# A change to a kernel

A Trainium2 kernel in raw Bass. Each change is traced through the code before it is run; then its result is given, and at the end why.

## The kernel

This version passes the check below. Parts that the changes do not touch are left out, as marked.

~~~python
from contextlib import ExitStack
import concourse.bass as bass
from concourse import mybir
F32 = mybir.dt.float32
F32R = mybir.dt.float32r
F16 = mybir.dt.float16
BF16 = mybir.dt.bfloat16
F8 = mybir.dt.float8e4
I32 = mybir.dt.int32
ALU = mybir.AluOpType
ACT = mybir.ActivationFunctionType
AX_X = mybir.AxisListType.X
P = 128
B, T, D = 8, 256, 512
KT = D // P
# ... lines 16 to 25 left out
def bcast(ap, dim, n):
    u = ap.unsqueeze(dim)
    shape = list(u.shape)
    shape[dim] = n
    return u.to_broadcast(shape)
# ... lines 31 to 37 left out
def prepare(nc, ctx, ident, neg_half, x, W_b, W_a, conv_w, dt_bias, A_log, norm_weight):
    sh = Shared()
    def keep(name, shape, dt):
        return ctx.enter_context(nc.sbuf_tensor(name, shape, dt))
# ... lines 42 to 55 left out
    with ExitStack() as st:
        def sb(name, shape, dt):
            return st.enter_context(nc.sbuf_tensor(name, shape, dt))
        def ps(name, shape, dt):
            return st.enter_context(nc.psum_tensor(name, shape, dt))
        def sem(name):
            return st.enter_context(nc.semaphore(name))
# ... lines 63 to 89 left out
        ps_t = [ps(f"ps_t{i}", [P, D], F32) for i in range(2)]
# ... lines 91 to 325 left out
def delta_rule(nc, sh, W_qkv, W_z, out_t):
    with ExitStack() as st:
        def sb(name, shape, dt):
            return st.enter_context(nc.sbuf_tensor(name, shape, dt))
        def sem(name):
            return st.enter_context(nc.semaphore(name))
# ... lines 332 to 400 left out
        r_split, diag_done, rk_ps, k_done = sem("r_split"), sem("diag_done"), sem("rk_ps"), sem("k_done")
        z_th_done, z_mul, z_done = sem("z_th_done"), sem("z_mul"), sem("z_done")
        gate_done = sem("gate_done")
        def two(name):
            return [sem(f"{name}{s}") for s in S]
# ... lines 406 to 448 left out
        with nc.Block() as block:
# ... lines 450 to 480 left out
            def _(pe):
                def project(n, g, p, first, last):
                    tok = bass.ds(N2 * p, N2)
                    for part in range(first, last):
                        j, k = part // KT, part % KT
                        if k == 0:
                            pe.wait_ge(w_lo_done, TILES * g + j + 1)
                            if j < 2:
                                pe.wait_ge(decay_done[j], n + 1)
                            elif j < 4:
                                pe.wait_ge(out_done[j - 2], n + 1)
                            else:
                                pe.wait_ge(proj_ev, TILES * n + j - 1)
                        cols = slice(P * j, P * j + P)
                        out = proj[j % 2][:, :]
                        pe.matmul(out, w_lo[:, k, cols], sh.xn_hi[:, k, tok], start=(k == 0), stop=False)
                        pe.matmul(out, w_hi[:, k, cols], sh.xn_lo[:, k, tok], start=False, stop=False)
                        product = pe.matmul(out, w_hi[:, k, cols], sh.xn_hi[:, k, tok], start=False, stop=(k == KT - 1))
                        if k == KT - 1:
                            product.then_inc(proj_ps, 1)
                def decay_sums(n):
                    pe.wait_ge(k_done, n + FIRST)
# ... lines 503 to 509 left out
                def scores(n):
                    pe.wait_ge(k_done, n + FIRST)
# ... lines 512 to 680 left out
            def _(act):
                def tile_copy(n, j):
# ... lines 683 to 691 left out
                    else:
                        act.wait_ge(z_done, n + 1 + FIRST)
                        act.activation(z_raw[:, j - 4, :], src, ACT.Copy).then_inc(proj_ev, 1)
                def split(g, j):
                    act.wait_ge(w_in[j % 2], 16 * (TILES // 2 * g + j // 2 + 1))
                    act.activation(w_hi[:, :, P * j:P * j + P], w_raw[j % 2][:, :, :], ACT.Copy).then_inc(w_hi_done, 1)
# ... lines 698 to 705 left out
                def step(n, project, next_g):
# ... lines 707 to 714 left out
                    for s in S:
                        act.wait_ge(kk_done[s], n + 1)
                        act.activation(kk_off[s][:, :], bank_a[s][:, 1, :], ACT.Copy).then_inc(kk_off_done[s], 1)
                    for s in S:
                        act.wait_ge(qk_done[s], n + 1)
                        act.activation(qk_off[s][:, :], bank_b[s][:, 1, :], ACT.Copy).then_inc(qk_off_done[s], 1)
                    if project:
                        tile_copy(n, 0)
                    for s in S:
                        act.wait_ge(t0_ps[s], n + 1)
                        act.activation(inv[s][:, :, :].rearrange("p (a h) c -> p a (h c)", a=2),
                                       bank_b[s][:, 0:2, :].bitcast(F16), ACT.Copy).then_inc(t_done[s], 1)
                    for s in S:
                        act.wait_ge(v_ps[s], n + 1)
                        act.activation(v_r[s][:, :, :], bank_a[s][:, 0:2, :], ACT.Copy)
                        act.activation(v[s][:, :, :], bank_a[s][:, :, :], ACT.Copy).then_inc(v_done[s], 1)
                    if project:
                        tile_copy(n, 1)
                    for l in range(LEVELS):
                        for s in S:
                            if l < LEVELS - 1:
                                act.wait_ge(t_ps[s], (LEVELS - 1) * n + l + 1)
                                act.activation(inv[s][:, :, :], bank_b[s][:, :, :], ACT.Copy).then_inc(t_done[s], 1)
                        for s in S:
                            act.wait_ge(x_ps[s], LEVELS * n + l + 1)
                            if l < LEVELS - 1:
                                act.activation(inv_t[s][:, :, :], bank_a[s][:, :, :], ACT.Copy).then_inc(x_done[s], 1)
                            else:
                                act.activation(inv_r[s][:, :, :], bank_a[s][:, :, :], ACT.Copy).then_inc(x_done[s], 1)
# ... lines 744 to 752 left out
                    def w_copy(k):
                        for s in S:
                            act.wait_ge(w_ps[s], 4 * n + 2 * k + 1)
                            act.activation(w[s][:, 2 * k:2 * k + 2, :], bank_c[s][:, 0:2, :],
                                           ACT.Copy).then_inc(w0_done[s], 1)
# ... lines 758 to 764 left out
                    for s in S:
                        act.wait_ge(v2_done[s], n + 1)
                        act.activation(v_r[s][:, :, :], v[s][:, 2:4, :], ACT.Copy).then_inc(vr_done[s], 1)
# ... lines 768 to 777 left out
                    for s in S:
                        act.wait_ge(o_ps[s], 2 * n + 1)
                        act.activation(o[s][:, 0:2, :], bank_a[s][:, 0:2, :], ACT.Copy).then_inc(o0_done[s], 1)
# ... lines 781 to 792 left out
            def _(dve):
# ... lines 794 to 807 left out
                def split(j, count):
                    dve.wait_ge(w_hi_done, count)
                    cols = slice(P * j, P * j + P)
                    dve.tensor_tensor(w_lo[:, :, cols], w_raw[j % 2][:, :, :], w_hi[:, :, cols].bitcast(F32),
                                      ALU.subtract).then_inc(w_lo_done, 1)
# ... lines 813 to 817 left out
                def variances(n):
                    for s in S:
                        dve.wait_ge(oss_done[s], n + 1)
                        dve.wait_ge(gate_done, 4 * n + 1)
                        dve.tensor_tensor(o_var[s][:, :].rearrange("p (k e) -> p k e", k=2),
                                          o_ss[s][:, :].rearrange("p (k e) -> p k e", k=2),
                                          bcast(q_last[:, 1, 2 * s:2 * s + 2], 2, 2), ALU.mult).then_inc(ovar[s], 1)
# ... lines 825 to 846 left out
                def step(n, project, next_g):
# ... lines 848 to 859 left out
                    def start(s):
                        dve.wait_ge(level_done[s], LEVELS * n + 1)
                        dve.tensor_tensor(inv_t[s][:, :, :], ident4, a_level[s][:, 0, :, :],
                                          ALU.subtract).then_inc(x0_done[s], 1)
# ... lines 864 to 882 left out
                    for l in range(LEVELS):
                        for s in S:
                            dve.wait_ge(r_ps[s], LEVELS * n + l + 1)
                            dve.tensor_tensor(i_less_r[s][:, :, :], ident4, bank_c[s][:, :, :],
                                              ALU.subtract).then_inc(r_done[s], 1)
# ... lines 888 to 902 left out
                    def take_residual(k):
                        for s in S:
                            dve.wait_ge(aw_ps[s], 2 * n + k + 1)
                            dve.tensor_tensor(resid[s][:, 0:2, :], v[s][:, 2 * k:2 * k + 2, :], bank_b[s][:, 0:2, :],
                                              ALU.subtract).then_inc(res_done[s], 1)
# ... lines 908 to 941 left out
                    if project:
                        dve.wait_ge(rk_ps, n + 1 + FIRST)
                        dve.wait_ge(silu_done, 3 * n + 3)
                        dve.tensor_tensor(k_unit[:, :], qkv[:, 1, :], proj[0][:, :], ALU.mult).then_inc(k_done, 1)
# ... lines 946 to 952 left out
                    for s in S:
                        dve.wait_ge(o_ps[s], 2 * n + 2)
                        dve.wait_ge(off_done[s], n + 1)
                        dve.tensor_tensor(o[s][:, 2:4, :], bank_c[s][:, 0:2, :], o_off[s][:, :, :],
                                          ALU.subtract).then_inc(o1_done[s], 1)
# ... lines 958 to 977 left out
            def _(pool):
                def normalise(n):
# ... lines 980 to 982 left out
                    for s in S:
                        pool.wait_ge(opow[s], n + 1)
                        pool.tensor_tensor(o_scale[s][:, :].rearrange("p (k e) -> p k e", k=2),
                                           o_pow[s][:, :].rearrange("p (k e) -> p k e", k=2),
                                           bcast(q_last[:, 0, 2 * s:2 * s + 2], 2, 2), ALU.mult).then_inc(oscale[s], 1)
# ... lines 988 to 997 left out
                def step(n, project):
# ... lines 999 to 1012 left out
                    if project:
# ... lines 1014 to 1023 left out
                        pool.tensor_tensor(r_lo[:, :], r_norm[:, 4:8], r_hi[:, :].bitcast(F32), ALU.subtract).then_inc(r_split, 1)
# ... lines 1025 to 1036 left out
def attend(nc, ident, neg_half, x, ctx_in, out_t, W_out, Wc, bc, w_gate, w_up, w_down, x2_dram, xq_dram, wq_dram):
    HEADS, GROUPS, HD = 16, 4, 32
    PER = HEADS // GROUPS
    SCALE = float(HD) ** -0.5
    KO = HV
    KE = KO // 2
    U = range(2)
    E = range(2)
    QB = 32
# ... lines 1046 to 1049 left out
    with ExitStack() as st:
        def sb(name, shape, dt):
            return st.enter_context(nc.sbuf_tensor(name, shape, dt))
        def sem(name):
            return st.enter_context(nc.semaphore(name))
        def two(name):
            return [sem(f"{name}{u}") for u in U]
        wo_hi = sb("wo_hi", [P, KO, D], F32R)
        wo_lo = sb("wo_lo", [P, KO, D], F32R)
        wc_hi = sb("wc_hi", [P, KT, D], F32R)
        wc_lo = sb("wc_lo", [P, KT, D], F32R)
        bc_row = sb("bc_row", [P, D], F32)
# ... lines 1062 to 1068 stand in the diff
        x_in = [sb(f"x_in{u}", [P, D], F32) for u in U]
        x1 = [sb(f"x1_{u}", [P, D], F32) for u in U]
# ... lines 1071 to 1077 stand in the diff
        rstd = [sb(f"rstd1_{u}", [P, 1], F32) for u in U]
        neg_max = [sb(f"neg_max{u}", [P, PER], F32) for u in U]
        shift = [sb(f"shift{u}", [P, PER], F32) for u in U]
        sums = [sb(f"sums{u}", [P, PER], F32) for u in U]
        r_sums = [sb(f"r_sums{u}", [P, PER], F32) for u in U]
        probs = [sb(f"probs{u}", [P, PER, T], F32) for u in U]
        probs_t = [sb(f"probs_t{u}", [P, 2, PER, P], F32) for u in U]
        mix_hi = [sb(f"mix_hi{u}", [P, KT, P], F32R) for u in U]
        mix_lo = [sb(f"mix_lo{u}", [P, KT, P], F32R) for u in U]
        q_stats = [sb(f"q_stats{u}", [P, 6], F32) for u in U]
# ... lines 1088 to 1094 stand in the diff
        wq_raw = [sb(f"wq_raw{i}", [P, D], F32) for i in range(RAW)]
        wq_y = [sb(f"wq_y{i}", [P, D], F32) for i in range(2)]
        wq_step = sb("wq_step", [P, D], F32)
        wq_t = sb("wq_t", [P, D], F32)
        wq_q = [sb(f"wq_q{i}", [P, D], BF16) for i in range(2)]
# ... lines 1100 to 1106 stand in the diff
        ps_s = [[st.enter_context(nc.psum_tensor(f"ps_s{u}{i}", [P, 2 * T], F32)) for i in range(2)] for u in U]
        ps_v = [st.enter_context(nc.psum_tensor(f"ps_v{u}", [P, KT, P], F32)) for u in U]
        ps_y = st.enter_context(nc.psum_tensor("ps_y", [P, D], F32))
        ps_t = st.enter_context(nc.psum_tensor("ps_c", [P, D], F32))
        wo_in = [sem(f"wo_in{i}") for i in range(4)]
# ... lines 1112 to 1123 stand in the diff
                                                                two("pt0_done"), two("pt1_done"), two("pv_ps"))
        mhi_done, mlo_done, c_ps, x2_done, x2_dma = (two("mhi_done"), two("mlo_done"), two("c_ps"), two("x2_done"),
                                                     two("x2_dma"))
        q_var_done, q_rstd_done, xm_done, x_blocks, xy_done, x8_done, xq_done, xq_dma = (
            two("q_var_done"), two("q_rstd_done"), two("xm_done"), two("x_blocks"), two("xy_done"), two("x8_done"),
            two("xq_done"), two("xq_dma"))
        wq_in, wq_dma = [sem(f"wq_in{i}") for i in range(RAW)], two("wq_dma")
        wq_blocks, wq_scaled, wq_steps, wq_round, wq_done = (sem("wq_blocks"), sem("wq_scaled"), sem("wq_steps"),
                                                             sem("wq_round"), sem("wq_done"))
        def by_block(ap):
            return ap.rearrange("p (n q) -> p n q", q=QB)
        def last_tile(b, c, u):
            return (b, c, 0) if u else (b, c - 1, 1) if c else (b - 1, GROUPS - 1, 1)
        o_by_batch = out_t.rearrange("n s d c -> (n s) d c")[4:, :, :].rearrange("(g b) d (e t) -> b e d g t", b=B, e=2)
        with nc.Block() as block:
            @block.sync
            def _(sp):
# ... lines 1141 to 1149 left out
                def load_context(b):
                    sp.wait_ge(rep_done, b)
                    sp.dma_start(ctx_k[:, :, :], ctx_in[bass.ds(b, 1), :, :].rearrange("a (k t) c -> t (a k) c", t=P)
                                 ).then_inc(ctx_k_in, 16)
                def load_values(b):
                    for u in U:
                        sp.wait_ge(pv_ps[u], GROUPS * b)
                    sp.dma_start(ctx_v[:, :, :], ctx_in[bass.ds(b, 1), :, :].rearrange("a (k t) c -> t (a k) c", t=P)
                                 ).then_inc(ctx_v_in, 16)
                def load_chunk(b, i):
# ... lines 1160 to 1162 left out
                    if i < 4:
                        rows = (w_gate, w_up)[i // 2].rearrange("(n p) d -> n p d", p=P)
# ... lines 1165 to 1174 left out
                def store_tokens(b, u):
                    sp.wait_ge(x2_done[u], b + 1)
                    sp.dma_start(x2_dram[bass.ds(2 * b + u, 1), :, :].rearrange("a p d -> (a p) d"),
                                 x2[u][:, :]).then_inc(x2_dma[u], 16)
# ... lines 1179 to 1227 left out
                for u in U:
                    sp.dma_start(wc_raw[u], Wc.rearrange("(u o p) c -> u p o c", p=P, o=2)[u]).then_inc(wc_in, 16)
                sp.dma_start(bc_row[:, :], bc.partition_broadcast(P)).then_inc(wc_in, 16)
# ... lines 1231 to 1258 left out
            def _(pe):
                PIECES = 4 * KE // 2
                def project(b, first, last):
                    for piece in range(first, last):
                        u, e, i = piece // KE, piece // (KE // 2) % 2, piece % (KE // 2)
                        if isinstance(b, int) and b == 0 and e == 0:
                            pe.wait_ge(wo_lo_done, 2 * i + 2)
                        if i == 0:
                            pe.wait_ge(o_lo_done[e], 2 * b + u + 1)
                            if e == 0:
                                pe.wait_ge(x1_done[1 - u], b + u)
                        for g in (2 * i, 2 * i + 1):
                            k = 2 * g + e
                            begin, end = e == 0 and g == 0, e == 1 and g == KE - 1
                            pe.matmul(ps_y[:, :], o_lo[e][:, g, :], wo_hi[:, k, :], start=begin, stop=False)
                            pe.matmul(ps_y[:, :], o_hi[e][:, g, :], wo_lo[:, k, :], start=False, stop=False)
                            product = pe.matmul(ps_y[:, :], o_hi[e][:, g, :], wo_hi[:, k, :], start=False, stop=end)
                        if i == KE // 2 - 1:
                            product.then_inc(y_ps[u] if e else o_used, 1)
                def queries(b, u):
                    pe.wait_ge(xn_done[u], b + 1)
                    pe.wait_ge(*((q_done[0], b + 1) if u else (k_done, 2 * b + 1)))
                    for c in range(KT):
                        last = pe.transpose(ps_t[:, P * c:P * c + P], xn[u][:, P * c:P * c + P], ident[:, :])
                    last.then_inc(t_ps[u], 1)
                def keys(b, half):
                    if half == 0:
                        pe.wait_ge(rep_done, b + 1)
                        pe.wait_ge(x2_done[1], max(b - 1, 0) if isinstance(b, int) else b - 1)
                    else:
                        pe.wait_ge(q_done[1], b + 1)
                    for i in range(2):
                        for k in range(2):
                            rows = k_rep[:, k, 2 * half + i, :, :].rearrange("p j d -> p (j d)")
                            last = pe.transpose(ps_t[:, T * i + P * k:T * i + P * k + P], rows, ident[:, :])
                    last.then_inc(k_ps, 1)
                def scores(b, c, u):
                    if c in (0, 2):
                        pe.wait_ge(k_done, 2 * b + 1 + c // 2)
                    if c == 0:
# ... lines 1299 to 1308 stand in the diff
                        for j in range(PER):
                            last = pe.transpose(ps_s[u][k][:, P * j:P * j + P], probs[u][:, j, P * k:P * k + P], ident[:, :])
                    last.then_inc(pt_ps[u], 1)
                def mix(b, c, u):
                    if c == 0:
                        pe.wait_ge(mlo_done[u], b)
                        pe.wait_ge(ctx_v_in, 16 * (b + 1))
                    for k in range(2):
                        pe.wait_ge((pt0_done, pt1_done)[k][u], GROUPS * b + c + 1)
                        for j in range(PER):
                            last = pe.matmul(ps_v[u][HD * j:HD * j + HD, c, :], ctx_v[:, k, HD * c:HD * c + HD],
                                             probs_t[u][:, k, j, :], start=(k == 0), stop=(k == 1))
                    last.then_inc(pv_ps[u], 1)
                def combine(b, u):
# ... lines 1323 to 1325 left out
                    if u == 0:
                        pe.wait_ge(k_done, min(2 * b + 4, 2 * B) if isinstance(b, int) else 2 * b + 4)
                    else:
                        pe.wait_ge(x2_done[0], b + 1)
                    for k in range(KT):
                        pe.matmul(ps_t[:, :], mix_lo[u][:, k, :], wc_hi[:, k, :], start=(k == 0), stop=False)
                        pe.matmul(ps_t[:, :], mix_hi[u][:, k, :], wc_lo[:, k, :], start=False, stop=False)
                        last = pe.matmul(ps_t[:, :], mix_hi[u][:, k, :], wc_hi[:, k, :], start=False, stop=(k == KT - 1))
                    last.then_inc(c_ps[u], 1)
# ... lines 1335 to 1340 stand in the diff
                            if (c, u) == (0, 0):
                                if before:
# ... lines 1343 to 1356 stand in the diff
                                if (c, u) == (0, 0):
                                    keys(b, 1)
                                if (c, u) in ((0, 1), (1, 0)):
                                    combine(b - 1, c)
                            if after:
                                if (c, u) == (2, 0):
                                    keys(b + 1, 0)
                                if (c, u) == (3, 0):
                                    queries(b + 1, 0)
                project(0, 0, PIECES // 2)
                pe.wait_ge(wc_in, 48)
                for o in range(KT):
                    if o >= 1:
                        pe.wait_ge(wc_t_done, o)
                    for c in range(KT):
                        last = pe.transpose(ps_t[:, P * c:P * c + P], wc_raw[o // 2][:, o % 2, P * c:P * c + P], ident[:, :])
# ... lines 1373 to 1379 stand in the diff
                keys(0, 1)
                step(0, False, True, True)
# ... lines 1382 to 1386 left out
                turn_probs(B - 1, GROUPS - 1, 1)
                mix(B - 1, GROUPS - 1, 1)
# ... lines 1389 to 1391 left out
            def _(act):
                def split(b, u, e):
                    act.wait_ge(o_in[e], 16 * (2 * b + u + 1))
                    act.wait_ge(*((y_ps[1 - u], b + u) if e else (o_used, 2 * b + u)))
                    act.activation(o_hi[e][:, :, :], o_raw[e][:, :, :], ACT.Copy).then_inc(o_hi_done[e], 1)
                def repeat_keys(b):
                    act.wait_ge(ctx_k_in, 16 * (b + 1))
                    act.wait_ge(k_ps, 2 * b)
                    for k in range(2):
                        last = act.activation(k_rep[:, k, :, :, :],
                                              bcast(ctx_k[:, k, :].rearrange("p (c d) -> p c d", c=GROUPS), 2, PER), ACT.Copy)
                    last.then_inc(rep_done, 1)
# ... lines 1404 to 1420 stand in the diff
                    for j in range(PER):
                        last = act.activation(probs[u][:, j, :], ps_s[u][j // 2][:, T * (j % 2):T * (j % 2) + T], ACT.Exp,
                                              bias=shift[u][:, j:j + 1], scale=SCALE, accum_out=sums[u][:, j:j + 1])
                    last.then_inc(exp_done[u], 1)
                def normalise(b, c, u):
                    act.wait_ge(rs_done[u], GROUPS * b + c + 1)
                    for j in range(PER):
                        last = act.activation(probs[u][:, j, :], probs[u][:, j, :], ACT.Copy, scale=r_sums[u][:, j:j + 1])
                    last.then_inc(norm_done[u], 1)
                def turned(b, c, u):
                    act.wait_ge(pt_ps[u], GROUPS * b + c + 1)
                    act.wait_ge(pv_ps[u], GROUPS * b + c)
                    act.activation(probs_t[u][:, 0, :, :].rearrange("p j s -> p (j s)"), ps_s[u][0][:, :],
                                   ACT.Copy).then_inc(pt0_done[u], 1)
                def mixed(b, u):
                    act.wait_ge(pv_ps[u], GROUPS * (b + 1))
                    act.wait_ge(c_ps[u], b)
                    act.activation(mix_hi[u][:, :, :], ps_v[u][:, :, :], ACT.Copy).then_inc(mhi_done[u], 1)
# ... lines 1439 to 1466 left out
                for i in range(WP):
                    act.wait_ge(wo_in[i % 4], 16 * (i // 4 + 1))
                    act.activation(wo_hi[:, 2 * i:2 * i + 2, :], wo_raw[i % 4], ACT.Copy).then_inc(wo_hi_done, 1)
# ... lines 1470 to 1474 left out
                for o in range(KT):
# ... lines 1476 to 1480 left out
                    act.activation(turned_rows, ps_t[:, :].rearrange("p (k t) -> p k t", k=KT), ACT.Copy).then_inc(wc_t_done, 1)
                    act.wait_ge(wc_t_done, o + 1)
                    act.activation(wc_hi[:, :, cols], turned_rows, ACT.Copy).then_inc(wc_hi_done, 1)
# ... lines 1484 to 1497 left out
                turned(B - 1, GROUPS - 1, 1)
# ... lines 1499 to 1501 left out
            def _(dve):
                def split(b, u, e):
# ... lines 1504 to 1509 stand in the diff
                    dve.wait_ge(x1b_done[u], b)
                    dve.tensor_tensor(x1[u][:, :], x_in[u][:, :], ps_y[:, :], ALU.add).then_inc(x1_done[u], 1)
# ... lines 1512 to 1523 left out
                def maxima(b, c, u):
                    dve.wait_ge(s_ps[u], GROUPS * b + c + 1)
# ... lines 1526 to 1529 left out
                    dve.wait_ge(max_done[u], GROUPS * b + c + 1)
                    dve.wait_ge(exp_done[u], GROUPS * b + c)
                    dve.tensor_scalar(shift[u][:, :], neg_max[u][:, :], SCALE, None, ALU.mult).then_inc(shift_done[u], 1)
                def reciprocals(b, c, u):
                    dve.wait_ge(exp_done[u], GROUPS * b + c + 1)
                    dve.wait_ge(norm_done[u], GROUPS * b + c)
                    dve.reciprocal(r_sums[u][:, :], sums[u][:, :]).then_inc(rs_done[u], 1)
                def turned(b, c, u):
                    dve.wait_ge(pt_ps[u], GROUPS * b + c + 1)
                    dve.wait_ge(pv_ps[u], GROUPS * b + c)
                    dve.tensor_copy(probs_t[u][:, 1, :, :].rearrange("p j s -> p (j s)"),
                                    ps_s[u][1][:, :]).then_inc(pt1_done[u], 1)
                def mixed(b, u):
                    dve.wait_ge(mhi_done[u], b + 1)
                    dve.tensor_tensor(mix_lo[u][:, :, :], ps_v[u][:, :, :], mix_hi[u][:, :, :].bitcast(F32),
                                      ALU.subtract).then_inc(mlo_done[u], 1)
                def finish(b, u):
# ... lines 1547 to 1549 left out
                    dve.tensor_tensor(x2[u][:, :], ps_t[:, :], x1b[u][:, :], ALU.add).then_inc(x2_done[u], 1)
                def token_variance(b, u):
                    dve.wait_ge(x2_done[u], b + 1)
                    dve.bn_stats(q_stats[u][:, :], x2[u][:, :])
                    dve.drain()
                    dve.bn_aggr(q_moments[u][:, :], q_stats[u][:, :])
                    dve.drain()
                    dve.tensor_scalar(q_var[u][:, :], q_moments[u][:, 1:2], LN_EPS, None, ALU.add).then_inc(q_var_done[u], 1)
# ... lines 1558 to 1569 stand in the diff
                        dve.tensor_scalar(x_pow[u][:, :].bitcast(I32), x_max[u][:, :].bitcast(I32), EXP, None,
                                          ALU.bitwise_and).then_inc(x_blocks[u], 1)
                    for u in U:
# ... lines 1573 to 1575 left out
                                          ALU.mult).then_inc(x_blocks[u], 1)
                    for u in U:
                        dve.wait_ge(x_blocks[u], 4 * b + 3)
# ... lines 1579 to 1587 stand in the diff
                    rounds = not scales or not isinstance(b, int) or 6 * b + i > 0
                    if scales:
                        n = CHUNKS * b + i
                        raw = wq_raw[i % RAW]
                        dve.wait_ge(wq_in[i % RAW], 16 * (CHUNKS // RAW * b + i // RAW + 1))
                        dve.tensor_reduce(wq_max[:, :], by_block(raw[:, :]), AX_X, ALU.max,
# ... lines 1594 to 1622 left out
                def step(b, before, after, further):
                    for c in range(GROUPS):
                        for u in U:
                            if before and (c, u) in ((1, 0), (1, 1)):
# ... lines 1627 to 1635 stand in the diff
                                split(b + 1, 1, u)
                            if after and (c, u) == (3, 1):
                                layernorm(b + 1, 1)
# ... lines 1639 to 1644 stand in the diff
                                chunk(b, (0, 1, 2, None, 3, None, 4, 5)[2 * c + u])
                            if after and (c, u) == (2, 0):
                                layernorm(b + 1, 0)
                            if before:
                                if (c, u) == (1, 1):
                                    for tile in U:
                                        token_variance(b - 1, tile)
                                if (c, u) == (2, 0):
# ... lines 1653 to 1658 stand in the diff
                for i in range(WP):
                    dve.wait_ge(wo_hi_done, i + 1)
                    part = slice(2 * i, 2 * i + 2)
                    dve.tensor_tensor(wo_lo[:, part, :], wo_raw[i % 4], wo_hi[:, part, :].bitcast(F32),
                                      ALU.subtract).then_inc(wo_lo_done, 1)
                    if i == 3:
                        split(0, 0, 1)
                split(0, 1, 0)
                residual(0, 0)
                variance(0, 0)
                for o in range(KT):
                    dve.wait_ge(wc_hi_done, o + 1)
                    cols = slice(P * o, P * o + P)
                    dve.tensor_tensor(wc_lo[:, :, cols], wc_t[o % 2][:, :].rearrange("p (k t) -> p k t", k=KT),
                                      wc_hi[:, :, cols].bitcast(F32), ALU.subtract).then_inc(wc_done, 1)
                    if o == 1:
                        split(0, 1, 1)
                residual(0, 1)
# ... lines 1677 to 1684 stand in the diff
                    step(b, True, True, True)
                step(B - 2, True, True, False)
                step(B - 1, True, False, False)
                turned(B - 1, GROUPS - 1, 1)
# ... lines 1689 to 1693 left out
                    token_variance(B - 1, u)
                token_norms(B - 1)
                token_scales(B - 1)
# ... lines 1697 to 1703 stand in the diff
                def bias(b, u):
                    pool.wait_ge(x1_done[u], b + 1)
                    pool.wait_ge(x2_done[u], b)
                    pool.tensor_tensor(x1b[u][:, :], x1[u][:, :], bc_row[:, :], ALU.add).then_inc(x1b_done[u], 1)
                def token_rstd(b, u):
                    pool.wait_ge(q_var_done[u], b + 1)
                    pool.tensor_tensor(q_rstd[u][:, :], q_var[u][:, :], neg_half[:, 0:1], ALU.pow).then_inc(q_rstd_done[u], 1)
# ... lines 1711 to 1720 stand in the diff
                def chunk(b, i):
                    scales = b is not None
                    n = CHUNKS * b + i if scales else B * CHUNKS
                    if scales:
# ... lines 1725 to 1727 left out
                        pool.tensor_tensor(by_block(wq_y[i % 2][:, :]), by_block(wq_raw[i % RAW][:, :]),
                                           bcast(wq_inv[i % 2][:, :], 2, QB), ALU.mult).then_inc(wq_scaled, 1)
                    if not scales or not isinstance(b, int) or n > 0:
# ... lines 1731 to 1736 left out
                        pool.tensor_tensor(wq_t[:, :], wq_t[:, :], wq_step[:, :], ALU.subtract).then_inc(wq_round, 1)
# ... lines 1738 to 1768 left out
                pool.wait_ge(wc_in, 48)
# ... lines 1770 to 1781 left out
def feed_forward(nc, ident_f32, x2_dram, xq_dram, wq_dram, out):
    I = 4 * D
    QB = 32
# ... lines 1785 to 1790 left out
    U = range(2)
    with ExitStack() as st:
        def sb(name, shape, dt):
            return st.enter_context(nc.sbuf_tensor(name, shape, dt))
        def sem(name):
            return st.enter_context(nc.semaphore(name))
        def two(name):
            return [sem(f"{name}{u}") for u in U]
# ... lines 1799 to 1803 left out
        x2 = [sb(f"x2f_{u}", [P, D], F32) for u in U]
# ... lines 1805 to 1819 left out
        id_done = sem("id_done")
        wgu_in, wd_in = [sem(f"wgu_in{i}") for i in range(B)], [sem(f"wd_in{i}") for i in range(B)]
        wt_ps, wt_done = two("wt_ps"), two("wt_done")
        xq_in, x2_in, y_dma = two("xqf_in"), two("x2f_in"), two("y_dma")
        xq_ps, xqt_done = sem("xq_ps"), sem("xqt_done")
        g_ps, silu_done, in_done = sem("g_ps"), sem("gsilu_done"), sem("in_done")
        i_blocks, i8_done, iq_done = sem("i_blocks"), [two(f"i8_done{u}") for u in U], sem("iq_done")
        iq_ps, iqt_done = two("iq_ps"), two("iqt_done")
        d_ps, y_done = sem("dn_ps"), sem("y_done")
        def by_block(ap):
            return ap.rearrange("p (n q) -> p n q", q=QB)
# ... lines 1831 to 1845 left out
        with nc.Block() as block:
# ... lines 1847 to 1953 left out
            def _(act):
                def tokens(m, u):
# ... lines 1956 to 1959 left out
                    act.activation(xq_t[u][:, :, :], ps_x[:, :, :], ACT.Copy).then_inc(xqt_done, 1)
# ... lines 1961 to 1966 left out
                def turned(m, u, h):
# ... lines 1968 to 1971 left out
                    act.activation(iq_t[u][:, HALF * h:HALF * h + HALF, :], ps_q[h][:, :, :], ACT.Copy).then_inc(iqt_done[h], 1)
                def slot(m, u, this, last, following):
# ... lines 1974 to 1985 left out
                    if isinstance(m, int) and 2 * m + u == 0:
                        for b in range(0, B, 2):
                            act.wait_ge(wt_ps[0], B + b // 2 + 1)
                            act.activation(down_t[:, 2 * b:2 * b + 2, :],
                                           ps_q[0][:, :, :].rearrange("p (k r) c -> p k (r c)", k=2),
                                           ACT.Copy).then_inc(wt_done[0], 1)
# ... lines 1992 to 1996 left out
            def _(dve):
# ... lines 1998 to 2002 left out
                def quantise(m, u, h):
                    n = 2 * m + u
                    i = 2 * n + h
                    half = inter[u][:, I // 2 * h:I // 2 * h + I // 2]
# ... lines 2007 to 2009 left out
                    dve.tensor_reduce(i_max[:, :], by_block(half), AX_X, ALU.max, apply_absolute_value=True).then_inc(i_blocks, 1)
# ... lines 2011 to 2024 left out
                def residual(m, u):
# ... lines 2026 to 2029 left out
                    dve.tensor_tensor(y[u][:, :], ps_d[:, :], x2[u][:, :], ALU.add).then_inc(y_done, 1)
# ... lines 2031 to 2052 left out
            def _(pool):
                pool.tensor_copy(ident[:, :], ident_f32[:, :]).then_inc(id_done, 1)
                def slot(m, u, this, last, following):
                    if this:
                        for h in range(2):
                            pool.wait_ge(id_done, 1)
                            pool.wait_ge(i8_done[u][h], m + 1)
                            half = slice(I // 2 * h, I // 2 * h + I // 2)
# ... lines 2061 to 2099 left out
~~~

## The check

Each version is built for the chip and then run in the instruction-level simulator with its race detector on. The run must end, and the outputs must be finite and agree with the reference within bounds. A version can fail by a data race, a semaphore race, a deadlock, NaN or inf, wrong values, a read of memory that it has not written, or a refusal by the build. The simulator fills memory that was never written with NaN and refuses most reads of bytes that still belong to an earlier tile. The race detector takes semaphore waits and drains, with what follows from them, as order. Queue order serves between TensorE's matmuls and transposes, except in the row-tile case below; on another engine it does not order a compute instruction's write after an earlier compute instruction's read, whatever the distance. It also counts as data races, when nothing orders them, two engines on one PSUM bank and 32-partition quadrant, reads included; two matmuls from different row tiles of one tiling mode into one bank and quadrant; and two Pool instructions in which different Q7 cores both read or both write the same 16 partitions, the cores being counted from each operand's start partition. A wait on an engine's compute instruction covers its earlier compute instructions. Most reads of SBUF or PSUM bytes last written under another tensor's name are refused, padding included.

## Change 1, to the kernel above

~~~diff
--- before.py
+++ after.py
@@ -1062,7 +1062,7 @@
         ctx_k = sb("ctx_k", [P, 2, P], F32)
         ctx_v = sb("ctx_v", [P, 2, P], F32)
         k_rep = sb("k_rep", [P, 2, GROUPS, PER, HD], F32)
-        k_blocks = sb("k_blocks", [P, GROUPS, PER, T], F32)
+        k_t = sb("k_t", [P, 2, GROUPS, T], F32R)
         o_raw = [sb(f"o_raw{e}", [P, KE, P], F32) for e in E]
         o_hi = [sb(f"o_hi{e}", [P, KE, P], F32R) for e in E]
         o_lo = [sb(f"o_lo{e}", [P, KE, P], F32R) for e in E]
@@ -1071,7 +1071,8 @@
         x1b = [sb(f"x1b_{u}", [P, D], F32) for u in U]
         x2 = [sb(f"x2_{u}", [P, D], F32) for u in U]
         xn = [sb(f"xn1_{u}", [P, D], F32) for u in U]
-        q_t = [sb(f"q_t{u}", [P, KT, P], F32) for u in U]
+        q_hi = [sb(f"q_hi{u}", [P, KT, P], F32R) for u in U]
+        q_lo = [sb(f"q_lo{u}", [P, KT, P], F32R) for u in U]
         stats = [sb(f"stats1_{u}", [P, 6], F32) for u in U]
         moments = [sb(f"moments1_{u}", [P, 2], F32) for u in U]
         var_eps = [sb(f"var_eps1_{u}", [P, 1], F32) for u in U]
@@ -1088,7 +1089,8 @@
         q_moments = [sb(f"q_moments{u}", [P, 2], F32) for u in U]
         q_var = [sb(f"q_var{u}", [P, 1], F32) for u in U]
         q_rstd = [sb(f"q_rstd{u}", [P, 1], F32) for u in U]
-        xm = [sb(f"xm{u}", [P, D], F32) for u in U]
+        xm_both = sb("xm", [P, 2, D], F32)
+        xm = [xm_both[:, u, :] for u in U]
         x_max, x_pow, x_inv, x_scale = ([sb(f"{n}{u}", [P, NB], F32) for u in U] for n in ("x_max", "x_pow", "x_inv", "x_scale"))
         x_8 = [sb(f"x_8{u}", [P, D], F8) for u in U]
         x_q = [sb(f"x_q{u}", [P, D], BF16) for u in U]
@@ -1100,7 +1102,7 @@
         wq_max, wq_pow = sb("wq_max", [P, NB], F32), sb("wq_pow", [P, NB], F32)
         wq_inv, wq_scale = ([sb(f"{n}{i}", [P, NB], F32) for i in range(2)] for n in ("wq_inv", "wq_scale"))
         wo_raw = ([probs[u][:, :, :].rearrange("p (o j) t -> p o (j t)", o=2) for u in U]
-                  + [sb("wo_raw", [P, 2, D], F32)[:, :, :], k_rep[:, :, :, :, :].rearrange("p k c j d -> p k (c j d)")])
+                  + [xm_both[:, :, :], k_rep[:, :, :, :, :].rearrange("p k c j d -> p k (c j d)")])
         WP = KO // 2
         wc_raw = [probs_t[u][:, :, :, :].rearrange("p o j t -> p o (j t)") for u in U]
         wc_t = x2
@@ -1112,12 +1114,13 @@
         wo_hi_done, wo_lo_done = sem("wo_hi_done"), sem("wo_lo_done")
         wc_in, wc_ps, wc_t_done, wc_hi_done, wc_done = (sem("wc_in"), sem("wc_ps"), sem("wc_t_done"), sem("wc_hi_done"),
                                                         sem("wc_done"))
-        k_zero, ctx_k_in, ctx_v_in, rep_done, k_ps, k_done = (sem("k_zero"), sem("ctx_k_in"), sem("ctx_v_in"),
-                                                              sem("rep_done"), sem("k_ps"), sem("k_done"))
+        ctx_k_in, ctx_v_in, rep_done, k_ps, k_hi_done, k_done = (sem("ctx_k_in"), sem("ctx_v_in"), sem("rep_done"),
+                                                                 sem("k_ps"), sem("k_hi_done"), sem("k_done"))
         o_in, o_hi_done, o_lo_done, o_used = two("o_in"), two("o_hi_done"), two("o_lo_done"), sem("o_used")
         x_dma, y_ps = two("x_dma"), two("y_ps")
         x1_done, x1b_done, stat, var_done, rstd_done, xn_done = (two("x1_done"), two("x1b_done"), two("stat1_"), two("var1_"),
                                                                  two("rstd1_done"), two("xn1_done"))
+        q_hi_done, s_half = two("q_hi_done"), sem("s_half")
         t_ps, q_done, s_ps, max_done, shift_done, exp_done = (two("t1_ps"), two("q_done"), two("s_ps"), two("max_done"),
                                                               two("shift_done"), two("exp_done"))
         rs_done, norm_done, pt_ps, pt0_done, pt1_done, pv_ps = (two("rs_done"), two("norm_done"), two("pt_ps"),
@@ -1299,10 +1302,18 @@
                         pe.wait_ge(q_done[u], b + 1)
                     pe.wait_ge(pt0_done[u], GROUPS * b + c)
                     pe.wait_ge(pt1_done[u], GROUPS * b + c)
-                    for i in range(2):
-                        last = pe.matmul(ps_s[u][i][:, :], q_t[u][:, c, :], k_blocks[:, c, 2 * i:2 * i + 2, :],
-                                         start=True, stop=True)
-                    last.then_inc(s_ps[u], 1)
+                    score_heads(c, u, 0).then_inc(s_half, 1)
+                def score_heads(c, u, first):
+                    for j in (first, first + 2):
+                        rows = slice(HD * j, HD * j + HD)
+                        out = ps_s[u][j // 2][:, T * (j % 2):T * (j % 2) + T]
+                        pe.matmul(out, q_lo[u][rows, c, :], k_t[rows, 0, c, :], start=True, stop=False)
+                        pe.matmul(out, q_hi[u][rows, c, :], k_t[rows, 1, c, :], start=False, stop=False)
+                        last = pe.matmul(out, q_hi[u][rows, c, :], k_t[rows, 0, c, :], start=False, stop=True)
+                    return last
+                def other_scores(b, c, u):
+                    pe.wait_ge(s_half, 2 * GROUPS * b + 2 * c + u + 1)
+                    score_heads(c, u, 1).then_inc(s_ps[u], 1)
                 def turn_probs(b, c, u):
                     pe.wait_ge(norm_done[u], GROUPS * b + c + 1)
                     for k in range(2):
@@ -1335,6 +1346,14 @@
                 AHEAD = KE // 2
                 def step(b, before, after, further):
                     done = AHEAD
+                    def pieces(count):
+                        nonlocal done
+                        for piece in range(done, done + count):
+                            if piece < PIECES and after:
+                                project(b + 1, piece, piece + 1)
+                            elif piece >= PIECES and further:
+                                project(b + 2, piece - PIECES, piece - PIECES + 1)
+                        done += count
                     for c in range(GROUPS):
                         for u in U:
                             scores(b, c, u)
@@ -1343,14 +1362,11 @@
                                     queries(b, 1)
                                 else:
                                     project(1, 0, AHEAD)
+                            pieces(1)
+                            other_scores(b, c, u)
                             if before or c + u:
                                 turn_probs(*last_tile(b, c, u))
-                            for piece in range(done, done + (2, 1, 1, 3, 2, 3, 2, 2)[2 * c + u]):
-                                done += 1
-                                if piece < PIECES and after:
-                                    project(b + 1, piece, piece + 1)
-                                elif piece >= PIECES and further:
-                                    project(b + 2, piece - PIECES, piece - PIECES + 1)
+                            pieces((1, 0, 0, 2, 1, 2, 1, 1)[2 * c + u])
                             if before or c + u:
                                 mix(*last_tile(b, c, u))
                             if before:
@@ -1373,7 +1389,6 @@
                     last.then_inc(wc_ps, 1)
                     project(0, PIECES // 2 + 2 * o, PIECES // 2 + 2 * o + 2)
                 pe.wait_ge(wc_t_done, KT)
-                pe.wait_ge(k_zero, 1)
                 keys(0, 0)
                 for u in U:
                     queries(0, u)
@@ -1404,17 +1419,14 @@
                 def queries(b, u):
                     act.wait_ge(t_ps[u], b + 1)
                     act.wait_ge(s_ps[u], GROUPS * b)
-                    act.activation(q_t[u][:, :, :], ps_t[:, :].rearrange("p (k t) -> p k t", k=KT),
-                                   ACT.Copy).then_inc(q_done[u], 1)
+                    act.activation(q_hi[u][:, :, :], ps_t[:, :].rearrange("p (k t) -> p k t", k=KT),
+                                   ACT.Copy).then_inc(q_hi_done[u], 1)
                 def keys(b, half):
                     act.wait_ge(k_ps, 2 * b + half + 1)
                     if not isinstance(b, int) or b:
                         act.wait_ge(s_ps[1], GROUPS * b - 2 + 2 * half)
-                    for j in range(PER):
-                        rows = slice(HD * j, HD * j + HD)
-                        last = act.activation(k_blocks[rows, 2 * half:2 * half + 2, j, :],
-                                              ps_t[rows, :].rearrange("p (c t) -> p c t", c=2), ACT.Copy)
-                    last.then_inc(k_done, 1)
+                    act.activation(k_t[:, 0, 2 * half:2 * half + 2, :], ps_t[:, :].rearrange("p (c t) -> p c t", c=2),
+                                   ACT.Copy).then_inc(k_hi_done, 1)
                 def weigh(b, c, u):
                     act.wait_ge(shift_done[u], GROUPS * b + c + 1)
                     act.wait_ge(pt_ps[u], GROUPS * b + c)
@@ -1504,6 +1516,15 @@
                     dve.wait_ge(o_hi_done[e], 2 * b + u + 1)
                     dve.tensor_tensor(o_lo[e][:, :, :], o_raw[e][:, :, :], o_hi[e][:, :, :].bitcast(F32),
                                       ALU.subtract).then_inc(o_lo_done[e], 1)
+                def queries(b, u):
+                    dve.wait_ge(q_hi_done[u], b + 1)
+                    dve.tensor_tensor(q_lo[u][:, :, :], ps_t[:, :].rearrange("p (k t) -> p k t", k=KT),
+                                      q_hi[u][:, :, :].bitcast(F32), ALU.subtract).then_inc(q_done[u], 1)
+                def keys(b, half):
+                    dve.wait_ge(k_hi_done, 2 * b + half + 1)
+                    groups = slice(2 * half, 2 * half + 2)
+                    dve.tensor_tensor(k_t[:, 1, groups, :], ps_t[:, :].rearrange("p (c t) -> p c t", c=2),
+                                      k_t[:, 0, groups, :].bitcast(F32), ALU.subtract).then_inc(k_done, 1)
                 def residual(b, u):
                     dve.wait_ge(y_ps[u], b + 1)
                     dve.wait_ge(x_dma[u], 16 * (b + 1))
@@ -1558,12 +1579,12 @@
                 def token_norms(b):
                     for u in U:
                         dve.wait_ge(q_rstd_done[u], b + 1)
-                        dve.tensor_scalar(xm[u][:, :], x2[u][:, :], q_moments[u][:, 0:1], q_rstd[u][:, 0:1], ALU.subtract,
+                        dve.tensor_scalar(xm[u], x2[u][:, :], q_moments[u][:, 0:1], q_rstd[u][:, 0:1], ALU.subtract,
                                           ALU.mult).then_inc(xm_done[u], 1)
                 def token_scales(b):
                     for u in U:
                         dve.wait_ge(xm_done[u], b + 1)
-                        dve.tensor_reduce(x_max[u][:, :], by_block(xm[u][:, :]), AX_X, ALU.max,
+                        dve.tensor_reduce(x_max[u][:, :], by_block(xm[u]), AX_X, ALU.max,
                                           apply_absolute_value=True).then_inc(x_blocks[u], 1)
                     for u in U:
                         dve.wait_ge(x_blocks[u], 4 * b + 1)
@@ -1579,9 +1600,9 @@
                         dve.reciprocal(x_inv[u][:, :], x_scale[u][:, :]).then_inc(x_blocks[u], 1)
                 def token_rounds(b):
                     for u in U:
-                        dve.wait_ge(k_zero, 1)
+                        dve.wait_ge(wc_in, 48)
                         dve.wait_ge(xy_done[u], b + 1)
-                        dve.tensor_scalar(x_8[u][:, :], xm[u][:, :], 7.5 / 64, -7.5 / 64, ALU.min, ALU.max,
+                        dve.tensor_scalar(x_8[u][:, :], xm[u], 7.5 / 64, -7.5 / 64, ALU.min, ALU.max,
                                           saturate=False).then_inc(x8_done[u], 1)
                 def chunk(b, i):
                     scales = b is not None
@@ -1627,9 +1648,13 @@
                                 finish(b - 1, u)
                             if after and (c, u) in ((1, 1), (3, 0)):
                                 residual(b + 1, 1 - u)
+                            if before and (c, u) == (0, 1):
+                                keys(b, 1)
                             maxima(b, c, u)
                             if before or c + u:
                                 turned(*last_tile(b, c, u))
+                            if after and (c, u) == (3, 1):
+                                queries(b + 1, 0)
                             if before and (c, u) in ((0, 1), (1, 0)):
                                 mixed(b - 1, c)
                             if after and (c, u) in ((1, 0), (1, 1)):
@@ -1639,6 +1664,8 @@
                             if further and (c, u) in ((2, 1), (3, 1)):
                                 split(b + 2, 0, c - 2)
                             reciprocals(b, c, u)
+                            if before and (c, u) == (0, 0):
+                                queries(b, 1)
                             if after and (c, u) in ((1, 1), (3, 0)):
                                 variance(b + 1, 1 - u)
                             if (c, u) not in ((1, 1), (2, 1)):
@@ -1653,6 +1680,9 @@
                                     token_norms(b - 1)
                                 if (c, u) == (2, 1):
                                     token_scales(b - 1)
+                            if after and (c, u) == (2, 1):
+                                keys(b + 1, 0)
+                            if before:
                                 if (c, u) == (3, 0):
                                     token_rounds(b - 1)
                 split(0, 0, 0)
@@ -1677,8 +1707,12 @@
                 variance(0, 1)
                 for u in U:
                     layernorm(0, u)
-                for e in E:
-                    split(1, 0, e)
+                split(1, 0, 0)
+                keys(0, 0)
+                for u in U:
+                    queries(0, u)
+                keys(0, 1)
+                split(1, 0, 1)
                 step(0, False, True, True)
                 step(1, True, True, True)
                 with dve.Fori(2, B - 2) as b:
@@ -1697,7 +1731,6 @@
                 token_rounds(B - 1)
             @block.gpsimd
             def _(pool):
-                pool.memset(k_blocks[:, :, :, :], 0.0).then_inc(k_zero, 1)
                 def scale(b, u):
                     pool.wait_ge(var_done[u], b + 1)
                     pool.tensor_tensor(rstd[u][:, :], var_eps[u][:, :], neg_half[:, 0:1], ALU.pow).then_inc(rstd_done[u], 1)
@@ -1711,10 +1744,10 @@
                 def scale_tokens(b, u):
                     pool.wait_ge(x_blocks[u], 4 * b + 4)
                     pool.wait_ge(xq_dma[u], 16 * b)
-                    pool.tensor_tensor(by_block(xm[u][:, :]), by_block(xm[u][:, :]), bcast(x_inv[u][:, :], 2, QB),
+                    pool.tensor_tensor(by_block(xm[u]), by_block(xm[u]), bcast(x_inv[u][:, :], 2, QB),
                                        ALU.mult).then_inc(xy_done[u], 1)
                 def quantise_tokens(b, u):
-                    pool.wait_ge(k_zero, 1)
+                    pool.wait_ge(wc_in, 48)
                     pool.wait_ge(x8_done[u], b + 1)
                     pool.tensor_tensor(by_block(x_q[u][:, :]), by_block(x_8[u][:, :]), bcast(x_scale[u][:, :], 2, QB),
                                        ALU.mult).then_inc(xq_done[u], 1)
~~~

### Trace

1. The hunks in order.
- `k_blocks` (F32) becomes `k_t` [P,2,4,256] F32R; `q_t` becomes `q_hi`, `q_lo` F32R.
- `xm` becomes two halves of `xm_both`, which also serves as `wo_raw[2]`.
- `k_zero` goes; `k_hi_done`, `q_hi_done[u]`, `s_half` come.
- PE scores split into `score_heads(c,u,0)` (heads 0, 2) and `other_scores` (heads 1, 3), on 32-row operands, into `ps_s[u][0..1]`.
- PE `step`: `pieces(1)` and `other_scores` are inserted; the counts drop by 1 each. The PE wait on `k_zero` goes.
- ACT `queries` and `keys` write the hi parts; new DVE `queries` and `keys` write the lo parts from `ps_t` and increment `q_done`, `k_done`.
- `xm[u]` indexing changes; the `k_zero` waits become `wc_in >= 48`; the DVE calls are placed; the Pool memset goes.

2. Space. `k_blocks` was 16 KiB, `k_t` is 8 KiB; q grows from 4 to 8 KiB; the 4 KiB `wo_raw` tensor goes. The total falls by 8 KiB.

3. Shapes. lhsT `q_lo[u][rows,c,:]` is [32,128], rhs `k_t[rows,0,c,:]` is [32,256], out is [128,256] fp32. Both operands start at partition 32j, and the Trainium skill, "TensorE: Matmul & The Clock Gate", allows tile positions 0/32/64/96. `k_rep` repeats each group's keys over the four j blocks, so rows 32j of `k_t` hold group c's key. The arithmetic matches. On F32R operands in a 32-row tile the Trainium skill does not say.

4. Written-bits. Head 0 opens columns 0:256 of `ps_s[u][0]` with `start=True` and closes its three matmuls; head 1 later clears the bank's bits, not the data, and writes 256:512. No group is open at that moment.

5. Row tiles into one bank. Head 0 (rows 0) goes to bank 0, head 2 (rows 64) to bank 1: different banks. Head 1 (rows 32) enters bank 0 and head 3 (rows 96) bank 1 after `pe.wait_ge(s_half, 2*GROUPS*b + 2*c + u + 1)`. The values run 1 at (0,0,0), 8 at (0,3,1), 9 at (1,0,0), 64 at (7,3,1), equal to the count of `scores` calls. The increment sits on head 2's last matmul and covers head 0. The next use of `ps_s[u]` by row tile 0 waits on `pt0_done[u]` and `pt1_done[u]`, which follow `turn_probs`, `norm_done`, and `s_ps`. Bank sharing between row tiles is ordered throughout.

6. Piece counts. Old sum 2+1+1+3+2+3+2+2 = 16; new sum 8 + 8 = 16, with `done` advanced alike. Per tile the totals are unchanged; only the first piece moves ahead of `turn_probs(last_tile)`, and `other_scores` (the `s_ps` increment) now comes after that piece.

7. Two engines on `ps_t`. DVE reads it only after `q_hi_done` or `k_hi_done`, so ACT's read is over. The PE rewrites it after `q_done` or `k_done`, now DVE's increments: `keys(b,1)` waits `q_done[1] >= b+1`, `queries(b,0)` waits `k_done >= 2b+1`, `queries(b,1)` waits `q_done[0]`, `combine(.,0)` waits `k_done >= 2b+4`. Each DVE op has one PSUM input.

8. Overwrites of `k_t` and q. ACT `keys(b+1,0)` waits `s_ps[1] >= 4b+2`, which is `other_scores(b,1,1)`, covering both row-tile pairs of groups 0 and 1 for both u. DVE's lo write follows through `k_hi_done`. ACT `queries(b+1,0)` waits `s_ps[0] >= 4b+4`, incremented by `other_scores(b,3,0)`, the last reader of `q_hi[0]` and `q_lo[0]`. ACT's hi write against DVE's earlier read of hi follows from `q_done`/`k_done` through the PE's scores.

9. The alias `wo_raw[2] = xm_both`. The DMA writes it under the name "xm", so name checks hold. The last readers are ACT's `wo_hi` copy and DVE's `wo_lo` subtraction. The first write is DVE `token_norms(0)`, after `q_rstd_done`, from `x2_done`, from `y_ps`, from `wo_lo_done >= 2*i+2`. For u=0, e=0 the pieces cover i up to KE/2-1, so the last wait is KE = KO/2 = WP, every subtraction. The write after read is ordered by semaphores.

10. The `wc_in >= 48` waits. Three DMAs of 16 each share `wc_in`, and 48 is their full sum, so only one set of increments meets it. The old `k_zero` guarded only the memset of `k_blocks`; `k_t` is fully written before each read, by `keys(0,0)` and `keys(0,1)` on both engines. Nothing else goes with the removed block.

11. Deadlock, tile (0,0) of step b. PE order: scores, `queries(b,1)`, piece, `other_scores`, `turn_probs(b-1,3,1)`, mix, `keys(b,1)`. DVE order: `maxima(b,0,0)`, `turned`, `reciprocals`, `queries(b,1)`. `maxima` needs the piece done first. That piece is number AHEAD = KE/2 of b+1: u=0, e=1, i=0, waiting `o_lo_done[1] >= 2(b+1)+1`. The DVE's `split(b+1,1,u)` at (1,0), (1,1) gives count 2(b+1)+2, so the count 2(b+1)+1 comes from `split(b+2,0,c-2)` of the previous step at (3,1), or from the prologue `split(1,0,1)`. It is met earlier. PE `keys(b,1)` waits for DVE `queries(b,1)`, after `reciprocals`, which needs ACT `weigh(b,0,0)`; ACT's order of calls is left out.

12. Tile (0,1). PE `scores(b,0,1)` needs `q_done[1]`, given at the end of DVE's (0,0). DVE `keys(b,1)` precedes `maxima` and needs PE `keys(b,1)`, issued earlier. PE `combine(b-1,0)` waits `k_done >= 2b+2`, met by it. No cycle.

13. The leading pieces elsewhere. With offsets AHEAD+2, +3, +4, +7, +9, +12, +14 and PIECES = 2·KE; the 16 pieces per step imply PIECES = 16, KE = 8, AHEAD = 4. Leading pieces are 4, 6, 7, 8, 11, 13, 16, 18. Piece 8 at (1,1) is u=1, e=0, i=0: it waits `o_lo_done[0] >= 2(b+1)+2`, from DVE `split(b+1,1,0)` at (1,0), and `x1_done[0] >= b+2`, from `residual(b+1,0)` at (1,1), placed before `maxima(b,1,1)` and needing only piece 7 and `finish`. `finish(b-1,1)` needs `combine(b-1,1)`, issued at (1,0). Piece 16 at (3,0) is b+2, u=0, e=0: it waits `o_lo_done[0] >= 2(b+2)+1`, from `split` at (2,1), and `x1_done[1] >= b+2`, from `residual(b+1,1)` at (3,0) before `maxima`, needing piece 15 from (2,1). Both close.

14. Tiles (2,1) to (3,1). DVE `keys(b+1,0)` ends (2,1); PE `queries(b+1,0)` at the end of (3,0) waits for it. DVE `queries(b+1,0)` at (3,1) needs ACT's copy, which needs that transpose and `s_ps[0] >= 4b+4`, both earlier on the PE. In the prologue the DVE order `keys(0,0)`, `queries(0,0)`, `queries(0,1)`, `keys(0,1)` matches the PE's. `project(1,0,AHEAD)` needs `split(1,0,0)`, issued before them.

15. Precision. The three-term hi/lo product is the fp32 product short of the lo·lo term, a second-order error.

16. No certain fault appears on the printed lines. The riskiest new access is head 1 and head 3 entering banks just written by other row tiles, closed by the `s_half` wait. Remaining risks are ACT's unseen call order against the later `q_done` and `k_done`, and a refusal of F32R row-tiled matmuls. The forecast is a pass.

Verdict before the run: it passes the check (chance of passing: 66 in 100).

### Result

The version passed the check.

## Why change 1 passed

A near version failed with a data race:

~~~text
PsumBankConflict: PSUM bank conflict (core 0): PE WRITE(ps_s00) and the earlier PE WRITE(ps_s00) both use PSUM bank 0, partitions 0-31, and nothing orders them: the earlier instruction is PE instruction #9757 and engine PE is only synchronized with PE instructions through #9750. PSUM collision: two Tensor Engine matmuls from different row tiles (stationary operands at SBUF partitions 0 and 32, tiling mode 32x128) write the same PSUM bank quadrant (partitions 0-127 and 0-127) without ordering. The PE array runs different row tiles of one tiling mode concurrently; on trn2 this is NRT error 1004 (PSUM_COLLISION) at 4 or more fp32 columns per matmul and silently wrong sums at 1-2 columns.
[cut]
~~~

From that version to this one (the hunks that bear on the fault; one other is left out):

~~~diff
--- before.py
+++ after.py
@@ -1121,5 +1121,5 @@
         x1_done, x1b_done, stat, var_done, rstd_done, xn_done = (two("x1_done"), two("x1b_done"), two("stat1_"), two("var1_"),
                                                                  two("rstd1_done"), two("xn1_done"))
-        q_hi_done = two("q_hi_done")
+        q_hi_done, s_half = two("q_hi_done"), sem("s_half")
         t_ps, q_done, s_ps, max_done, shift_done, exp_done = (two("t1_ps"), two("q_done"), two("s_ps"), two("max_done"),
                                                               two("shift_done"), two("exp_done"))
@@ -1303,5 +1303,7 @@
                     pe.wait_ge(pt0_done[u], GROUPS * b + c)
                     pe.wait_ge(pt1_done[u], GROUPS * b + c)
-                    for j in range(PER):
+                    score_heads(c, u, 0).then_inc(s_half, 1)
+                def score_heads(c, u, first):
+                    for j in (first, first + 2):
                         rows = slice(HD * j, HD * j + HD)
                         out = ps_s[u][j // 2][:, T * (j % 2):T * (j % 2) + T]
@@ -1309,5 +1311,8 @@
                         pe.matmul(out, q_hi[u][rows, c, :], k_t[rows, 1, c, :], start=False, stop=False)
                         last = pe.matmul(out, q_hi[u][rows, c, :], k_t[rows, 0, c, :], start=False, stop=True)
-                    last.then_inc(s_ps[u], 1)
+                    return last
+                def other_scores(b, c, u):
+                    pe.wait_ge(s_half, 2 * GROUPS * b + 2 * c + u + 1)
+                    score_heads(c, u, 1).then_inc(s_ps[u], 1)
                 def turn_probs(b, c, u):
                     pe.wait_ge(norm_done[u], GROUPS * b + c + 1)
@@ -1350,12 +1363,9 @@
                                 else:
                                     project(1, 0, AHEAD)
+                            pieces(1)
+                            other_scores(b, c, u)
                             if before or c + u:
                                 turn_probs(*last_tile(b, c, u))
-                            for piece in range(done, done + (2, 1, 1, 3, 2, 3, 2, 2)[2 * c + u]):
-                                done += 1
-                                if piece < PIECES and after:
-                                    project(b + 1, piece, piece + 1)
-                                elif piece >= PIECES and further:
-                                    project(b + 2, piece - PIECES, piece - PIECES + 1)
+                            pieces((1, 0, 0, 2, 1, 2, 1, 1)[2 * c + u])
                             if before or c + u:
                                 mix(*last_tile(b, c, u))
~~~

The riskiest place is the score matmuls. With `rows = slice(HD * j, HD * j + HD)` each head is a 32-row tile, and `ps_s[u][j // 2]` puts heads 0 and 1 into one bank, heads 2 and 3 into the other. The old kernel wrote each bank with one full-row matmul against the zero-padded `k_blocks`, so no two row tiles met.

The rule comes from the Trainium skill, "PSUM — Partial Sum Buffer": different row tiles may not write one bank at once, and software must order them. The check gives TensorE queue order no force between two matmuls from different row tiles of one tiling mode that write one bank and quadrant. Message and skill page agree.

The near version ran `for j in range(PER)` with no wait between heads. Its message names `ps_s00`, bank 0, stationary operands at partitions 0 and 32: head 1 following head 0 into `ps_s[0][0]`.

This version issues heads 0 and 2 first, into different banks, and increments with `score_heads(c, u, 0).then_inc(s_half, 1)`, on head 2's last matmul, which covers head 0. `other_scores` waits `pe.wait_ge(s_half, 2 * GROUPS * b + 2 * c + u + 1)` before heads 1 and 3, which also go to different banks. The count runs 1 to 64, one per `scores` call. The next tile on `ps_s[u]` waits `pt0_done[u]` and `pt1_done[u]`. A run on the chip: not run.

The trace in hindsight. Step 5 decided it; its counts 1, 8, 9, 64 recount correctly. Step 13's "needing only piece 7 and `finish`" is too narrow: `residual` also waits on `x_dma[u]` and `x1b_done[u]`. Step 13 inferred KE = 8 from the piece total, since `HV` is not printed. Step 9 rested on the left-out `WP`-loop loads and on left-out waits in `finish`. Steps 11 and 14 rested on ACT's left-out call order. The pass settles both open doubts for the check: that order gives no deadlock with `q_done` and `k_done` moved to the DVE, and the build accepts F32R matmuls on 32-row tiles.

To carry over. When a full-row matmul is split into 32-row tiles, list for each tile its operand start partition and its PSUM bank. Two tiles of one tiling mode with different start partitions that write one bank and quadrant need a wait or an explicit drain between them; for a wait, the increment may be on the earlier matmul or, as here, on a later one that covers it.
